# A change to a kernel

A Trainium2 kernel in raw Bass. Each change is traced through the code before it is run; then its result is given, and at the end why.

## The inputs

From the reference program:

~~~python
kernel_name = 'mk_xattn_seq_d4_seqx_r8_5ddb6a'
~~~

The reference program's inputs, by name, type and shape:

~~~text
x: float32 [16, 128, 256]
ctx_2048: float32 [16, 128, 256]
mask_BxS2_ik0: int32 [16, 128]
mask_1x1xSxS2_fc1: float32 [1, 1, 128, 128]
mask_Bx1xSxS2_ff1: float32 [16, 1, 128, 128]
L0_xattn_Wq: float32 [128, 128]
L0_xattn_Wk: float32 [128, 128]
L0_xattn_Wv: float32 [128, 128]
L0_xattn_Wo: float32 [128, 128]
L0_xattn_ln_q_g: float32 [128]
L0_xattn_ln_q_b: float32 [128]
L0_xattn_ln_kv_g: float32 [128]
L0_xattn_ln_kv_b: float32 [128]
L0_xattn_ffn_ln_g: float32 [128]
L0_xattn_ffn_ln_b: float32 [128]
L0_xattn_W1: float32 [128, 256]
L0_xattn_b1: float32 [256]
L0_xattn_W2: float32 [256, 128]
L0_xattn_b2: float32 [128]
L1_xattn_q_w: float32 [256, 256]
L1_xattn_q_b: float32 [256]
L1_xattn_kv_w: float32 [256, 512]
L1_xattn_kv_b: float32 [512]
L1_xattn_out_w: float32 [256, 256]
L1_xattn_out_b: float32 [256]
L1_xattn_postnorm_w: float32 [256]
L1_xattn_mlp_w1: float32 [256, 1024]
L1_xattn_mlp_b1: float32 [1024]
L1_xattn_mlp_w2: float32 [1024, 256]
L1_xattn_mlp_b2: float32 [256]
L2_xattn_ln1_scale: float32 [256]
L2_xattn_ln1_offset: float32 [256]
L2_xattn_wq1: float32 [256, 2048]
L2_xattn_bq1: float32 [2048]
L2_xattn_wk1: float32 [256, 2048]
L2_xattn_bk1: float32 [2048]
L2_xattn_wv1: float32 [256, 2048]
L2_xattn_bv1: float32 [2048]
L2_xattn_wo1: float32 [2048, 256]
L2_xattn_bo1: float32 [256]
L2_xattn_bias_k1: float32 [1, 1, 16, 128]
L2_xattn_bias_v1: float32 [1, 1, 16, 128]
L2_xattn_ln2_scale: float32 [256]
L2_xattn_ln2_offset: float32 [256]
L2_xattn_wq2: float32 [256, 2048]
L2_xattn_bq2: float32 [2048]
L2_xattn_wk2: float32 [256, 2048]
L2_xattn_bk2: float32 [2048]
L2_xattn_wv2: float32 [256, 2048]
L2_xattn_bv2: float32 [2048]
L2_xattn_wo2: float32 [2048, 256]
L2_xattn_bo2: float32 [256]
L2_xattn_bias_k2: float32 [1, 1, 16, 128]
L2_xattn_bias_v2: float32 [1, 1, 16, 128]
L2_xattn_ln_mlp_scale: float32 [256]
L2_xattn_ln_mlp_offset: float32 [256]
L2_xattn_w_fc1: float32 [256, 1024]
L2_xattn_b_fc1: float32 [1024]
L2_xattn_w_fc2: float32 [1024, 256]
L2_xattn_b_fc2: float32 [256]
L3_xattn_ln1_s: float32 [256]
L3_xattn_ln1_b: float32 [256]
L3_xattn_w_qkv: float32 [256, 768]
L3_xattn_b_qkv: float32 [768]
L3_xattn_w_ao: float32 [256, 256]
L3_xattn_b_ao: float32 [256]
L3_xattn_ln2_s: float32 [256]
L3_xattn_ln2_b: float32 [256]
L3_xattn_w_q: float32 [256, 256]
L3_xattn_b_q: float32 [256]
L3_xattn_w_kv: float32 [256, 512]
L3_xattn_b_kv: float32 [512]
L3_xattn_w_co: float32 [256, 256]
L3_xattn_b_co: float32 [256]
L3_xattn_ln3_s: float32 [256]
L3_xattn_ln3_b: float32 [256]
L3_xattn_w1: float32 [256, 1024]
L3_xattn_b1: float32 [1024]
L3_xattn_w2: float32 [1024, 256]
L3_xattn_b2: float32 [256]
~~~

## The kernel

This version passes the check below. Parts that the changes do not touch are left out, as marked.

~~~python
from contextlib import ExitStack
import numpy as np
import concourse.bass as bass
from concourse import mybir
F32 = mybir.dt.float32
F32R = mybir.dt.float32r
BF16 = mybir.dt.bfloat16
I32 = mybir.dt.int32
ALU = mybir.AluOpType
ACT = mybir.ActivationFunctionType
AX = mybir.AxisListType.X
P = 128
B = 16
D = 256
S = 128
H = 16
BANK = 512
SLOT = 32
# ... lines 19 to 30 left out
COL_AT = {}
# ... lines 32 to 39 left out
    def __init__(self, ap, full, free, jobs):
        self.ap, self.full, self.free, self.jobs = ap, full, free, jobs
# ... lines 42 to 44 left out
    def __init__(self, i, k, per):
        self.i, self.k, self.per = i, k, per
        self.n = i * per + k
# ... lines 48 to 116 left out
def inverse_root(pool, c, chain, at, value, out, eps, n):
    small = c.epsilons[:, 0 if eps == 1e-5 else 1:1 if eps == 1e-5 else 2].unsqueeze(1).to_broadcast([P, n, 1])
    pool.tensor_tensor(out=out, in0=value, in1=small, op=ALU.add).then_inc(chain, 1)
    pool.wait_ge(chain, at + 1)
    return pool.tensor_tensor(out=out, in0=out, in1=c.minus_half[:, 0:n].unsqueeze(2), op=ALU.pow)
def product(pe, out, left, right, start, stop):
    for n, (a, b) in enumerate(((0, 0), (1, 0), (0, 1))):
        last = pe.matmul(out, left[a], right[b], start=(start and n == 0), stop=(stop and n == 2))
# ... lines 125 to 136 left out
        def sb(n, shape, dt=F32):
            return ctx.enter_context(nc.sbuf_tensor(f"{name}_{n}", shape, dt))
        sems = []
        def sem(n):
            sems.append(ctx.enter_context(nc.semaphore(f"{name}_{n}")))
            return sems[-1]
        stats = sb("stats", [P, 2, 6])
        mean_var = sb("mean_var", [P, 2, 2])
        rstd = sb("rstd", [P, 2, 1])
        xn = sb("xn", [P, 2, D])
        psum = [ctx.enter_context(nc.psum_tensor(f"{name}_psum{i}", [P, BANK], F32)) for i in range(2)]
        turned = [Bank(psum[i], sem(f"turned_full{i}"), sem(f"turned_free{i}"), 1) for i in range(2)]
        stats_done = sem("stats_done")
        var_done = sem("var_done")
        rstd_done = sem("rstd_done")
        pool_chain = sem("pool_chain")
        xn_done = sem("xn_done")
        ctx.callback(clear_semaphores, nc, sems)
        block = ctx.enter_context(nc.Block())
        def turn(s):
            return s.i + s.k // 2 + 1
        @block.sync
        def _(sync):
            for bank in turned:
                sync.sem_inc(bank.free, 1)
        @block.gpsimd
        def _(pool):
            def period(fr, mid, _):
                if mid is not None:
                    p = mid.k % 2
                    pool.wait_ge(var_done, mid.n + 1)
                    inverse_root(pool, c, pool_chain, mid.n, mean_var[:, p:p + 1, 1:2], rstd[:, p:p + 1, :], 1e-5, 1)\
                        .then_inc(rstd_done, 1)
            pipelined3(pool, B, 2, period)
# ... lines 171 to 220 left out
        def sb(n, shape, dt=F32):
            return ctx.enter_context(nc.sbuf_tensor(f"{name}_{n}", shape, dt))
        sems = []
        def sem(n):
            sems.append(ctx.enter_context(nc.semaphore(f"{name}_{n}")))
            return sems[-1]
# ... lines 227 to 237 left out
        block = ctx.enter_context(nc.Block())
# ... lines 239 to 258 left out
        def _(pool):
            if not channels:
                for b in range(B):
                    pool.tensor_tensor(out=c.x[:, b, :], in0=c.x[:, b, :], in1=c.row(finish), op=ALU.add)\
                        .then_inc(bias_added, 1)
# ... lines 264 to 348 left out
        self.scale = scale
# ... lines 350 to 370 left out
LAYER3_SELF = Narrow("l3s", 2, 128, 128, 16, 1.0, 2, 3, 3, SCHEDULE3)
LAYER3_CROSS = Narrow("l3c", 2, 128, 128, 16, 1.0, 2, 3, 3, """
    tail1 begin0 masks stream0 begin1 stream1 score0 begin2 score1 score2 score3 stream2 tail2 parts stream3
    end turn tail3 early0 stream4 early1 stream5 blocks early2""")
def narrow_attention(c, z):
# ... lines 376 to 379 left out
    with ExitStack() as ctx:
        def sb(n, shape, dt=F32):
            return ctx.enter_context(nc.sbuf_tensor(f"{z.name}_{n}", shape, dt))
        sems = []
        def sem(n):
            sems.append(ctx.enter_context(nc.semaphore(f"{z.name}_{n}")))
            return sems[-1]
        QK = sb("QK", [P, 2, z.ct * (z.nq + z.nk)])
        QT = [QK[:, p, 0:z.ct * z.nq].rearrange("p (t q) -> p t q", t=z.ct) for p in range(2)]
        KT = [QK[:, p, z.ct * z.nq:].rearrange("p (t k) -> p t k", t=z.ct) for p in range(2)]
# ... lines 390 to 398 left out
        V = sb("V", [P, 2, z.kt, H, SLOT])
        neg_max_T = sb("neg_max_T", [P, 2, z.nq], BF16)
        width = z.ct * P
        neg_max = sb("neg_max", [P, z.qt, H])
        neg_max_bf = sb("neg_max_bf", [P, z.qt, P], BF16)
        PT = sb("PT", [P, 3, BANK])
        ctx_den = sb("ctx_den", [P, 4, z.nq])
        rden = sb("rden", [P, z.qt, H, 1])
        ctx_q = sb("ctx_q", [P, z.qt, H, z.dh])
        ctx_T = sb("ctx_T", [P, z.ct, z.nq])
# ... lines 409 to 422 left out
            stats = sb("stats", [P, 4, 6])
            mean_var = sb("mean_var", [P, 4, 2])
            rstd = sb("rstd", [P, 4, 1])
            xn = sb("xn", [P, 4, P])
# ... lines 427 to 433 left out
            ctx_in = sb("ctx_in", [P, 2, 2, S])
        if masked:
            mask_in = sb("mask_in", [P, 2, 2, S])
            mask_mul = sb("mask_mul", [P, 2, 2, S])
            mask_add = sb("mask_add", [P, 2, 2, S])
# ... lines 439 to 444 left out
        banks = [ctx.enter_context(nc.psum_tensor(f"{z.name}_psum{i}", [P, BANK], F32)) for i in range(8)]
# ... lines 446 to 448 left out
        front = group(0, "front", 2, z.early_jobs + z.score_jobs + 1)
# ... lines 450 to 460 left out
        set_up = sem("set_up")
        x_loaded = [sem(f"x_loaded{p}") for p in range(2)]
        mask_loaded = [sem(f"mask_loaded{p}") for p in range(2)]
        mask_made = sem("mask_made")
# ... lines 465 to 467 left out
        stats_done = sem("stats_done")
        var_done = sem("var_done")
        rstd_done = sem("rstd_done")
        rstd_part = sem("rstd_part")
        xn_done = sem("xn_done")
        scaled = sem("scaled")
# ... lines 474 to 479 left out
        max_done = sem("max_done")
        probs_ready = sem("probs_ready")
        rden_done = sem("rden_done")
# ... lines 483 to 488 left out
        block = ctx.enter_context(nc.Block())
# ... lines 490 to 494 left out
        def run(eng, stages):
            def period(early_step, score_step, stream_step, tail_step):
                for entry in z.schedule:
                    stage = entry.rstrip("0123456789")
                    step = {"begin": early_step, "early": early_step, "blocks": early_step,
                            "stream": stream_step, "tail": tail_step}.get(stage, score_step)
                    if stage in stages and step is not None:
                        stages[stage](step, int(entry[len(stage):] or 0))
            pipelined4(eng, B, per, period)
        N_JOB = z.early_jobs + z.score_jobs
        T, Q_JOB, K_JOB, V_JOBS = 0, (2 if l1 else 1), 1, ([3, 4] if l1 else [2])
# ... lines 506 to 657 left out
            def score(b, j):
                if masked:
                    bk, k = F(z.early_jobs + j)
                    pool.wait_ge(bk.free, bk.nth(b.n, k) + 1)
                    p = b.k % 2 if cross else 0
                    pool.tensor_tensor(out=by_head(s_biased[:, j % 2, :]), in0=by_head(s_masked[:, j % 2, :]),
                                       in1=all_heads(mask_add[:, p, 0, :]), op=ALU.add).then_inc(s_ready, 1)
# ... lines 665 to 771 left out
            def turn(b, _):
                bk, k = F(N_JOB)
                pe.wait_ge(max_done, b.times(3, 3))
                pe.wait_ge(bk.free, bk.nth(b.n, k))
                for q in range(z.qt):
                    last = pe.transpose(bk.ap[:, :].bitcast(BF16)[:, q * P:(q + 1) * P], neg_max_bf[:, q, :],
                                        c.ident_bf[:, :])
                last.then_inc(bk.full, 1)
# ... lines 780 to 880 left out
        def _(act):
# ... lines 882 to 934 left out
            def tail(b, m):
# ... lines 936 to 939 left out
                if m == CTX_T:
                    if l0:
                        last = act.activation(ctx_T[:, 0, :], bk.ap[:, 0:z.nq], ACT.Copy)
                    else:
                        name = "l1_v_b" if l1 else "l3_v_b2" if cross else "l3_v_b1"
                        for t in range(2):
                            last = act.activation(ctx_T[:, t, :], bk.ap[:, t * P:(t + 1) * P], ACT.Identity,
                                                  bias=c.col(name, t), scale=1.0)
                elif l0:
                    carry_wait(act, c)
                    if m == TAIL[-1]:
                        last = act.activation(c.nT_flat[:, bass.ds(b.n * 256, 256)], bk.ap[:, 0:256], ACT.Identity,
                                              bias=c.col("l0_ffn_b", 0), scale=c.col("l0_ffn_g", 0))
                    else:
                        last = act.activation(c.acc_flat[:, bass.ds(b.n * 256, 256)], bk.ap[:, 0:256], ACT.Copy)
                else:
                    carry_wait(act, c)
                    for t in range(2):
                        last = act.activation(c.nT[:, t, b.n, :], bk.ap[:, t * P:(t + 1) * P], ACT.Copy,
                                              scale=c.col("l1_post", t))
# ... lines 960 to 962 left out
        def _(dve):
# ... lines 964 to 993 left out
            def early(b, f):
# ... lines 995 to 999 left out
                for t in range(2 if l0 else 1):
                    kt = t if l0 else f - V_JOBS[0]
                    src = bk.ap[:, t * width:(t + 1) * width].rearrange("p (h d) -> p h d", h=H)
                    last = dve.tensor_copy(V[:, p, kt, :, 0:z.dh], src)
                last.then_inc(bk.free, 1)
            def blocks(b, _):
# ... lines 1006 to 1014 left out
            def score(b, j):
# ... lines 1016 to 1042 left out
            def turn(b, _):
                bk, k = F(N_JOB)
                dve.wait_ge(bk.full, bk.nth(b.n, k))
                dve.tensor_copy(neg_max_T[:, b.k % 2, :], bk.ap[:, :].bitcast(BF16)[:, 0:z.nq]).then_inc(bk.free, 1)
            def shift(b, n):
                bk, k = shifts[n % 2], n // 2
                dve.wait_ge(bk.full, bk.nth(b.n, k))
# ... lines 1050 to 1053 left out
                dve.tensor_tensor(out=t_shifted[:, n % 2, :], in0=t_masked[:, n % 3, :], in1=bk.ap[:, :],
                                  op=ALU.add).then_inc(bk.free, 1)
            def stream(b, n):
                if masked:
                    if n < z.turned_jobs:
                        p = b.k % 2 if cross else 0
                        bk, k = turned[n % 2], n // 2
                        dve.wait_ge(bk.full, bk.nth(b.n, k))
                        dve.tensor_tensor(out=by_head(t_masked[:, n % 3, :]), in0=by_head(bk.ap[:, :]),
                                          in1=all_heads(mask_mul[:, p, 1, :]), op=ALU.mult).then_inc(bk.free, 1)
                    if 1 <= n <= z.turned_jobs:
                        shift(b, n - 1)
                for i, cb in enumerate(context):
                    if n == (z.turned_jobs * (i + 1)) // len(context) + lag - 1:
                        dve.wait_ge(cb.full, b.n + 1)
# ... lines 1069 to 1071 left out
            def tail(b, m):
                p = b.k % 2
                bk, k = K(m)
                if m in TURN:
                    q = m - TURN[0]
                    dve.wait_ge(bk.full, bk.nth(b.n, k))
                    slots = bk.ap[:, :].rearrange("p (h s) -> p h s", h=H)
                    dve.reciprocal(rden[:, q, :, :], slots[:, :, z.dh:z.dh + 1]).then_inc(rden_done, 1)
                    dve.wait_ge(rden_done, b.times(z.qt, q + 1))
                    dve.tensor_tensor(out=ctx_q[:, q, :, :], in0=slots[:, :, 0:z.dh],
                                      in1=rden[:, q, :, :].to_broadcast([P, H, z.dh]), op=ALU.mult).then_inc(bk.free, 1)
                elif m == OUT:
                    dve.wait_ge(bk.full, bk.nth(b.n, k))
# ... lines 1085 to 1111 left out
                    else:
                        dve.tensor_tensor_reduce(out=rn[:, 0, :], in0=r[:, 0, :], in1=r[:, 0, :], scale=1.0 / D,
                                                 scalar=0.0, op0=ALU.mult, op1=ALU.add,
                                                 accum_out=mean_var_b[:, 0, 1:2]).then_inc(var_b_done, 1)
                        dve.wait_ge(rstd_b_done, b.n + 1)
                        dve.tensor_scalar(out=rn[:, 0, :], in0=r[:, 0, :], scalar1=rstd_b[:, 0, :], scalar2=None,
                                          op0=ALU.mult).then_inc(rn_done, 1)
            run(dve, {"begin": begin, "early": early, "blocks": blocks, "score": score, "parts": parts,
                                          "turn": turn, "stream": stream, "tail": tail})
class Order:
    def __init__(self, steps):
        self.steps = steps
    def place(self, *stages):
        return {step: n for n, step in enumerate(step for step in self.steps if step[0] in stages)}
    def run(self, stages):
        for stage, *at in self.steps:
            if stage in stages:
                stages[stage](*at)
# ... lines 1130 to 1135 left out
def order2():
# ... lines 1137 to 1140 left out
    steps = []
# ... lines 1142 to 1163 left out
def attention2(c):
    nc = c.nc
    order = order2()
    scale = float(P) ** -0.5
    W = S + 1
    with ExitStack() as ctx:
        def sb(n, shape, dt=F32):
            return ctx.enter_context(nc.sbuf_tensor(f"l2_{n}", shape, dt))
        sems = []
        def sem(n):
            sems.append(ctx.enter_context(nc.semaphore(f"l2_{n}")))
            return sems[-1]
# ... lines 1176 to 1180 left out
        ctx_in = c.ctx_parts
        n_in = c.n_parts
        query_bias = sb("query_bias", [P, 2, H])
        stats = sb("stats", [P, 4, 6])
        mean_var = sb("mean_var", [P, 4, 2])
        rstd = sb("rstd", [P, 4, 1])
        xn = sb("xn", [P, 4, D])
        n_full = sb("n_full", [P, 2, BANK])
        QT = sb("QT", [P, BANK])
        KT = sb("KT", [P, 4, W])
        V = c.values
        neg_max = sb("neg_max", [P, 4])
        probs = sb("probs", [P, 4, W])
        den = sb("den", [P, 4])
        rden = sb("rden", [P, 4])
        PT = sb("PT", [P, BANK])
        context = [sb(f"context_{n}", [P, BANK], F32R) for n in ("high", "low")]
        def bank(n, shape):
            return ctx.enter_context(nc.psum_tensor(f"l2_{n}_psum", shape, F32))
# ... lines 1200 to 1205 left out
        set_up = sem("set_up")
# ... lines 1207 to 1210 left out
        stats_done, var_done = sem("stats_done"), sem("var_done")
        rstd_part, rstd_done = sem("rstd_part"), sem("rstd_done")
        xn_done, x_biased, n_ready = sem("xn_done"), sem("x_biased"), sem("n_ready")
# ... lines 1214 to 1216 left out
        s_full, max_done, exp_done = sem("s_full"), sem("max_done"), sem("exp_done")
        rden_done, probs_ready = sem("rden_done"), sem("probs_ready")
# ... lines 1219 to 1221 left out
        ctx.callback(clear_semaphores, nc, sems)
        block = ctx.enter_context(nc.Block())
# ... lines 1224 to 1231 left out
        def batches(g):
            return slice(4 * g, 4 * g + 4)
# ... lines 1234 to 1236 left out
        def _(sync):
# ... lines 1238 to 1259 left out
            def value_weights(n):
# ... lines 1261 to 1263 left out
                if 2 <= n + 1 < 8:
                    sync.wait_ge(v_free, value_at["value", 4 * (n - 1) + 3, 3] + 1)
# ... lines 1266 to 1271 left out
        def _(pool):
            for a in range(2):
                at = COL_AT[f"l2_bq{a + 1}"][0]
                pool.tensor_scalar(out=query_bias[:, a, :], in0=c.cols[:, at:at + H], scalar1=scale, scalar2=None,
                                   op0=ALU.mult).then_inc(set_up, 1)
            def heads(j):
# ... lines 1278 to 1286 left out
                pool.tensor_tensor(out=low, in0=raw, in1=high.bitcast(F32), op=ALU.subtract).then_inc(heads_ready, 1)
            def value_weights(n):
# ... lines 1289 to 1291 left out
                if n >= 2:
                    pool.wait_ge(v_full, value_at["value", 4 * (n - 2) + 3, 3] + 1)
                pool.tensor_tensor(out=high, in0=value_raw[:, :], in1=c.one[:, :].to_broadcast([P, 2 * BANK]),
                                   op=ALU.mult).then_inc(value_high, 1)
# ... lines 1296 to 1301 left out
            def stats_root(n):
                pool.wait_ge(var_done, n + 1)
                inverse_root(pool, c, rstd_part, n, mean_var[:, :, 1:2], rstd[:, :, :], 1e-5, 4).then_inc(rstd_done, 1)
            def normed(n, t):
                a, g = n // 4, n % 4
                high, low = (part[:, t, batches(g), :].rearrange("p b s -> p (b s)") for part in n_in)
                pool.wait_ge(t_free, turn_at["normed", n, t] + 1)
                pool.tensor_tensor(out=low, in0=n_full[:, t, :], in1=high.bitcast(F32), op=ALU.subtract)\
                    .then_inc(n_ready, 1)
                if a < 2 and t == 1:
                    x = c.x[:, batches(g), :]
                    bias = c.row(f"l2_bo{a + 1}").unsqueeze(1).to_broadcast([P, 4, D])
                    pool.tensor_tensor(out=x, in0=x, in1=bias, op=ALU.add).then_inc(x_biased, 1)
            order.run({"heads": heads, "value_weights": value_weights, "stats": stats_root, "normed": normed})
        @block.tensor
        def _(pe):
            def weight(s, which):
                return [part[:, head_of(s) % HEAD_SLOTS, which, :] for part in head_w]
            def query(s):
# ... lines 1321 to 1330 left out
            def key(s):
                g = group(s)
                if s:
                    pe.wait_ge(k_free, s)
                for t in range(2):
                    last = product(pe, k_bank[:, :], [w[:, t * P:(t + 1) * P] for w in weight(s, 1)],
                                   [part[:, t, batches(g), :] for part in ctx_in], start=(t == 0), stop=(t == 1))
                last.then_inc(k_full, 1)
            def value(u, i):
# ... lines 1340 to 1348 left out
            def score(s):
                pe.wait_ge(q_free, s + 1)
                pe.wait_ge(k_free, s + 1)
                if s:
                    pe.wait_ge(exp_done, s)
                for i in range(4):
                    last = pe.matmul(scores[:, i // 2, i % 2, :], QT[:, i * S:(i + 1) * S], KT[:, i, :],
                                     start=True, stop=True)
                last.then_inc(s_full, 1)
            def turn(s):
                n = turn_at["turn", s]
                pe.wait_ge(probs_ready, s + 1)
                if n:
                    pe.wait_ge(t_free, n)
                for i in range(4):
                    last = pe.transpose(t_bank[:, i * S:(i + 1) * S], probs[:, i, 0:S], c.ident[:, :])
                last.then_inc(t_full, 1)
            def values_summed(s):
                u, hh = s // 4, s % 4
                pe.wait_ge(t_free, turn_at["turn", s] + 1)
                pe.wait_ge(v_free, value_at["value", u, 3] + 1)
# ... lines 1370 to 1388 left out
            def normed(n, t):
                at = turn_at["normed", n, t]
                pe.wait_ge(xn_done, n + 1)
                if at:
                    pe.wait_ge(t_free, at)
                for i in range(4):
                    last = pe.transpose(t_bank[:, i * S:(i + 1) * S], xn[:, i, t * P:(t + 1) * P], c.ident[:, :])
                last.then_inc(t_full, 1)
# ... lines 1397 to 1400 left out
        def _(act):
            act.wait_ge(set_up, 2)
            def query(s):
                act.wait_ge(q_full, s + 1)
                if s:
                    act.wait_ge(s_full, s)
                act.activation(QT[:, :], q_bank[:, :], ACT.Identity,
                               bias=query_bias[:, layer(s), head(s):head(s) + 1], scale=scale).then_inc(q_free, 1)
            def key(s):
                act.activation(KT[:, :, S:W], vector("bias_k", s).unsqueeze(1).to_broadcast([P, 4, 1]), ACT.Copy)
                act.wait_ge(k_full, s + 1)
                act.activation(KT[:, :, 0:S], k_bank[:, :].rearrange("p (i k) -> p i k", i=4), ACT.Identity,
                               bias=vector("bk", s), scale=1.0).then_inc(k_free, 1)
# ... lines 1414 to 1419 left out
            def exponents(s):
                act.wait_ge(max_done, s + 1)
                if s:
                    act.wait_ge(t_full, turn_at["turn", s - 1] + 1)
                for i in range(4):
                    last = act.activation(probs[:, i, :], scores[:, i // 2, i % 2, :], ACT.Exp,
                                          bias=neg_max[:, i:i + 1], scale=1.0, accum_out=den[:, i:i + 1])
                last.then_inc(exp_done, 1)
            def normed(n, t):
# ... lines 1429 to 1431 left out
                full = t_bank[:, :].rearrange("p (b s) -> p b s", b=4)
                act.wait_ge(t_full, turn_at["normed", n, t] + 1)
# ... lines 1434 to 1436 left out
                act.activation(n_full[:, t, :], t_bank[:, :], ACT.Identity, bias=beta, scale=gamma).then_inc(t_free, 1)
# ... lines 1438 to 1440 left out
        def _(dve):
            def stats_of(n):
# ... lines 1443 to 1447 left out
                last.then_inc(stats_done, 1)
                dve.wait_ge(stats_done, n + 1)
                for i in range(4):
                    last = dve.bn_aggr(mean_var[:, i, :], stats[:, i, :])
                last.then_inc(var_done, 1)
            def scaled(n):
                g = n % 4
                dve.wait_ge(rstd_done, n + 1)
                if n:
                    dve.wait_ge(t_full, turn_at["normed", n - 1, 1] + 1)
# ... lines 1458 to 1461 left out
                last.then_inc(xn_done, 1)
            def turn(s):
                dve.wait_ge(t_full, turn_at["turn", s] + 1)
                if s:
                    dve.wait_ge(c_full, s)
                dve.tensor_copy(PT[:, :], t_bank[:, :]).then_inc(t_free, 1)
            def maxima(s):
                dve.wait_ge(s_full, s + 1)
                dve.tensor_reduce(neg_max[:, :].rearrange("p (j i) -> p j i", j=2), scores, AX, ALU.max, negate=True)\
                    .then_inc(max_done, 1)
            def context_low(s):
                dve.wait_ge(c_high, s + 1)
                dve.scalar_tensor_tensor(out=context[1][:, :], in0=c_bank[:, :], scalar=vector("bias_v", s),
                                         in1=context[0][:, :].bitcast(F32), op0=ALU.add, op1=ALU.subtract)\
                    .then_inc(c_free, 1)
            def value(u, i):
                dve.wait_ge(v_full, value_at["value", u, i] + 1)
                if u >= 2:
                    dve.wait_ge(c_full, 4 * (u - 2) + 4)
                dve.tensor_tensor(out=V[:, u % 2, i, :], in0=v_bank[:, :], in1=value_rows[:, u // 4 % 2, 0, :],
                                  op=ALU.add).then_inc(v_free, 1)
            def add(s, half):
                dve.wait_ge(o_full, out_at["out_b" if half else "out_a", s] + 1)
                if s % 64 < 16:
                    dve.wait_ge(x_biased, layer(s) * 4 + group(s) + 1)
                b = 4 * group(s) + 2 * half
                x = c.x_flat[:, b * D:(b + 2) * D]
                dve.tensor_tensor(out=x, in0=x, in1=o_bank[:, :], op=ALU.add).then_inc(o_free, 1)
            def share(s):
                dve.wait_ge(exp_done, s + 1)
                dve.reciprocal(rden[:, :], den[:, :]).then_inc(rden_done, 1)
                dve.wait_ge(rden_done, s + 1)
                dve.tensor_tensor(out=probs[:, :, 0:S], in0=probs[:, :, 0:S],
                                  in1=rden[:, :].unsqueeze(2).to_broadcast([P, 4, S]), op=ALU.mult)\
                    .then_inc(probs_ready, 1)
# ... lines 1497 to 1502 stand in the diff
    with ExitStack() as ctx:
        def sb(n, shape, dt=F32):
            return ctx.enter_context(nc.sbuf_tensor(n, shape, dt))
        c.x_flat = sb("x", [P, B * D])
        c.x = c.x_flat[:, :].rearrange("p (b d) -> p b d", b=B)
        c.cols = sb("cols", [P, N_COLS])
        c.rows = sb("rows", [P, N_ROWS])
        c.ident = sb("ident", [P, P])
        c.ident_bf = sb("ident_bf", [P, P], BF16)
        c.ones_bf = sb("ones_bf", [P, P], BF16)
        c.minus_half = sb("minus_half", [P, 4])
        c.epsilons = sb("epsilons", [P, 2])
        c.quarter = sb("quarter", [P, 1])
        c.one = sb("one", [P, 1])
        c.waiter = sb("waiter", [P, 1])
        c.waiter_pool = sb("waiter_pool", [P, 8])
        c.waiter_act = sb("waiter_act", [P, 8])
        c.carried = 0
        c.shapes = sb("shapes", [P, 2 * H + H + 4])
        c.select = sb("select", [P, H + 4], BF16)
        c.select16 = c.select[:, 0:H]
        c.select4 = c.select[:, H:H + 4]
        def col(name, t):
            at, n = COL_AT[name]
            return c.cols[:, at + t:at + t + 1]
        def row(name):
            return c.rows[:, ROW_AT[name]:ROW_AT[name] + ROW_LEN[name]]
        def pair(name):
            return c.rows[:, ROW_AT[name]:ROW_AT[name] + 2 * S].rearrange("p (s c) -> p s c", s=2).unsqueeze(2)\
                .to_broadcast([P, 2, 2, S])
        def head_mask(dim):
            return c.shapes[:, 0:H] if dim == 8 else c.shapes[:, H:2 * H]
        c.col, c.row, c.pair, c.head_mask = col, row, pair, head_mask
        c.w = {}
        c.lasting = lambda n: ctx.enter_context(nc.semaphore(n))
        c.l1_loaded = c.lasting("l1_weights_loaded")
        c.l2_loaded = c.lasting("l2_loaded")
        c.ctx_loaded = c.lasting("ctx_loaded")
        c.ctx_high = c.lasting("ctx_high_ready")
        c.l3_loaded = c.lasting("l3_weights_loaded")
        def load_context(sync):
            for t in range(2):
                tile = dram["ctx_T"][:, t * P:(t + 1) * P, :].rearrange("b p s -> p b s")
                sync.dma_start(c.ctx_raw[:, t, :, :], tile).then_inc(c.ctx_loaded, 16)
        def split_context(dve):
            dve.wait_ge(c.ctx_loaded, 32)
# ... lines 1549 to 1553 left out
        def tokens_T(scope, name, side="left"):
            return scope.enter_context(nc.sbuf_tensor(name, [P, 2 * B * S], F32, side=side))
        def by_batch(flat):
            return flat[:, :].rearrange("p (t b s) -> p t b s", t=2, b=B)
        with ExitStack() as mid:
            with ExitStack() as two:
                with ExitStack() as early:
                    c.nT_flat = tokens_T(early, "nT_early")
                    c.nT = by_batch(c.nT_flat)
                    for name in WEIGHTS_01:
                        c.w[name] = early.enter_context(nc.sbuf_tensor(name, list(WEIGHTS_01[name]), F32))
                    with ExitStack() as first:
                        c.acc_flat = tokens_T(first, "acc")
                        with nc.sbuf_tensor("pos", [P, 4, P], F32) as pos:
                            c.pos = pos
                            load_constants(c)
                            narrow_attention(c, LAYER0)
                        mlp(c, "l0_mlp", c.w["l0_w1"], "l0_b1", c.w["l0_w2"], ACT.Gelu, P, 2 * P, "channels")
                    narrow_attention(c, LAYER1)
                    c.ctx_parts = [two.enter_context(nc.sbuf_tensor(f"ctx_{n}", [P, 2, B, S], F32R, side="right"))
                                   for n in ("high", "low")]
                    c.ctx_raw = by_batch(tokens_T(early, "ctx_raw"))
                    mlp(c, "l1_mlp", c.w["l1_w1"], "l1_b1", c.w["l1_w2"], ACT.Gelu_apprx_tanh, D, FF, "l1_b2",
                        load_ahead=load_context, beside=split_context)
                c.n_parts = [mid.enter_context(nc.sbuf_tensor(f"n_{n}", [P, 2, B, S], F32R)) for n in ("high", "low")]
                c.values = mid.enter_context(nc.sbuf_tensor("values", [P, 2, 4, BANK], F32))
                for i, (name, shape) in enumerate(WEIGHTS_2.items()):
                    c.w[name] = c.values[:, i, :, :].rearrange("p n k -> p (n k)")\
                        .rearrange("p (f n) -> p f n", f=shape[1])
                attention2(c)
            c.nT_flat = tokens_T(ctx, "nT_late", "right")
            c.nT = by_batch(c.nT_flat)
            for name in WEIGHTS_3:
# ... lines 1587 to 1595 stand in the diff
    "l0_w1": (P, 1, 2 * P), "l0_w2": (P, 2, P),
    "l1_wq": (P, 2, D), "l1_wk": (P, 2, D), "l1_wv": (P, 2, D), "l1_wo": (P, 2, D),
    "l1_w1": (P, 2, FF), "l1_w2": (P, 8, D),
}
LAYER1_WEIGHTS = [name for name in WEIGHTS_01 if name.startswith("l1")]
WEIGHTS_2 = {"l2_w1": (P, 2, FF), "l2_w2": (P, 8, D)}
WEIGHTS_3 = {
    "l3_wq": (P, 2, D), "l3_wk": (P, 2, D), "l3_wv": (P, 2, D), "l3_wao": (P, 2, D),
    "l3_wqc": (P, 2, D), "l3_wkc": (P, 2, D), "l3_wvc": (P, 2, D), "l3_wco": (P, 2, D),
    "l3_w1": (P, 2, FF), "l3_w2": (P, 8, D),
}
def positions():
    pos = np.arange(2 * P, dtype=np.float32)[:, None]
    div = np.exp(np.arange(0, P, 2, dtype=np.float32) * np.float32(-np.log(10000.0) / P)).astype(np.float32)
    ang = (pos * div).astype(np.float32)
    pe = np.zeros((2 * P, P), np.float32)
    pe[:, 0::2], pe[:, 1::2] = np.sin(ang), np.cos(ang)
    return pe
def laid_out(i):
    g = {k: np.asarray(v) for k, v in i.items()}
    a = {}
    a["x_T"] = g["x"].transpose(0, 2, 1)
    a["ctx_T"] = g["ctx_2048"].transpose(0, 2, 1)
# ... lines 1619 to 1623 left out
    a["cross_mask"] = np.stack([m, m.transpose(0, 2, 1)], 1)
    def tiles(w):
        return w.reshape(-1, P, w.shape[1]).transpose(1, 0, 2)
    kv_w = g["L1_xattn_kv_w"].reshape(D, D, 2)
# ... lines 1628 to 1679 left out
def kernel(**inputs):
# ... lines 1681 to 1684 left out
    dram = {k: nc.dram_tensor(f"in_{k}", v.shape, mybir.dt.from_np(v.dtype), kind="ExternalInput").ap()
# ... lines 1686 to 1690 left out
~~~

## The check

Each version is built for the chip and then run in the instruction-level simulator with its race detector on. The run must end, and the outputs must be finite and agree with the reference within bounds. A version can fail by a data race, a semaphore race, a deadlock, NaN or inf, wrong values, a read of memory that it has not written, or a refusal by the build. The simulator fills memory that was never written with NaN and refuses most reads of bytes that still belong to an earlier tile.

## Change 1, to the kernel above

~~~diff
--- before.py
+++ after.py
@@ -1497,6 +1497,412 @@
             order.run({"stats": stats_of, "scaled": scaled, "turn": turn, "score": maxima,
                        "context_low": context_low, "value": value, "out_a": lambda s: add(s, 0),
                        "out_b": lambda s: add(s, 1), "share": share})
+class Ring:
+    def __init__(self, banks, full, free, place):
+        self.banks, self.full, self.free, self.place = banks, full, free, place
+    def __call__(self, *job):
+        n = self.place[job]
+        i = n % len(self.banks)
+        return self.banks[i], self.full[i], self.free[i], n // len(self.banks)
+UNITS3 = 2 * B
+def order3():
+    stats_at = {n: 4 * n - 7 if n < 8 else 4 * n - 10 for n in range(12)}
+    steps = []
+    for p in range(-7, UNITS3 + 8):
+        def unit(stage, behind, *rest):
+            if 0 <= p - behind < UNITS3:
+                steps.append((stage, p - behind, *rest))
+        def quad(stage, s):
+            if 0 <= s < 4 * UNITS3:
+                steps.append((stage, s // 4, s % 4))
+        def projection(stage, ahead, t):
+            n = (p + ahead) // 4
+            if (p + ahead) % 4 == 0 and 0 <= n < 8:
+                steps.append((stage, n, t))
+        def norm(stage, behind, *rest):
+            steps.extend((stage, n, *rest) for n, at in stats_at.items() if at == p - behind)
+        for k in range(4):
+            s = 4 * p + k
+            quad("score", s)
+            quad("turn", s - 2)
+            quad("bias", s)
+            if k == 0:
+                unit("out", 2)
+                unit("blocks", -1, 0)
+                projection("query", 4, 0)
+                projection("key", 3, 0)
+                norm("normed", 2, 0)
+                norm("scaled", 1)
+            if k == 1:
+                unit("context", 1)
+                projection("query", 4, 1)
+                projection("key", 3, 1)
+                norm("normed", 2, 1)
+            if k == 2:
+                unit("value", -1)
+                unit("untangle", 1)
+                unit("blocks", -1, 1)
+                norm("stats", 0)
+            if k == 3:
+                unit("share", 1)
+                unit("context_T", 1)
+            quad("probs", s)
+    return Order(steps)
+def attention3(c):
+    nc = c.nc
+    order = order3()
+    QUADS = 4 * UNITS3
+    with ExitStack() as ctx:
+        def sb(n, shape, dt=F32):
+            return ctx.enter_context(nc.sbuf_tensor(f"l3_{n}", shape, dt))
+        sems = []
+        def sem(n):
+            sems.append(ctx.enter_context(nc.semaphore(f"l3_{n}")))
+            return sems[-1]
+        mask_in = sb("mask_in", [P, 3, S])
+        mask_mul = sb("mask_mul", [P, 3, S])
+        mask_add = sb("mask_add", [P, 3, S])
+        ctx_in = sb("ctx_in", [P, 2, 2, 4, S])
+        stats = sb("stats", [P, 4, 6])
+        mean_var = sb("mean_var", [P, 4, 2])
+        rstd = sb("rstd", [P, 4, 1])
+        xn = sb("xn", [P, 4, D])
+        QT = sb("QT", [P, 2, 2, BANK])
+        KT = sb("KT", [P, 2, 2, BANK])
+        blocks = sb("blocks", [P, 3, 8, S])
+        V = sb("V", [P, 2, H, SLOT])
+        product_of = sb("product", [P, 2, 4, S])
+        probs = sb("probs", [P, 3, 4, S])
+        neg_max = sb("neg_max", [P, 3, 4])
+        den = sb("den", [P, 2, H])
+        rden = sb("rden", [P, H, 1])
+        PT = sb("PT", [P, 4, BANK])
+        slots = sb("slots", [P, BANK])
+        ctx_q = sb("ctx_q", [P, H, 16])
+        ctx_T = sb("ctx_T", [P, 2, S])
+        banks = [ctx.enter_context(nc.psum_tensor(f"l3_psum{i}", [P, BANK], F32)) for i in range(8)]
+        def ring(at, n, what, *stages):
+            return Ring(banks[at:at + n], [sem(f"{what}{i}_full") for i in range(n)],
+                        [sem(f"{what}{i}_free") for i in range(n)], order.place(*stages))
+        front = ring(0, 2, "front", "normed", "query", "key", "value")
+        score_ring = ring(2, 2, "score", "score")
+        turn_ring = ring(4, 2, "turn", "turn")
+        context_ring = ring(6, 1, "context", "context")
+        back = ring(7, 1, "back", "untangle", "context_T", "out")
+        set_up = sem("set_up")
+        mask_loaded = [sem(f"mask_loaded{i}") for i in range(3)]
+        mask_made = sem("mask_made")
+        ctx_loaded = [sem(f"ctx_loaded{i}") for i in range(2)]
+        stats_done, var_done = sem("stats_done"), sem("var_done")
+        rstd_part, rstd_done = sem("rstd_part"), sem("rstd_done")
+        xn_done, x_biased = sem("xn_done"), sem("x_biased")
+        blocks_done, max_done, exp_done = sem("blocks_done"), sem("max_done"), sem("exp_done")
+        rden_done = sem("rden_done")
+        ctx.callback(clear_semaphores, nc, sems)
+        block = ctx.enter_context(nc.Block())
+        def is_cross(u):
+            return u >= B
+        def mask_slot(u):
+            return u % 2 if is_cross(u) else 2
+        def block_at(u, j):
+            n = 2 * u + j // 2
+            return n, n % 3
+        def batches(n):
+            return slice(4 * (n % 4), 4 * (n % 4) + 4)
+        def filled(eng, ring_, *job):
+            _, full, _, k = ring_(*job)
+            eng.wait_ge(full, k + 1)
+        def emptied(eng, ring_, *job):
+            _, _, free, k = ring_(*job)
+            eng.wait_ge(free, k + 1)
+        @block.sync
+        def _(sync):
+            def load_mask(u):
+                src = c.dram["cross_mask"][u - B, 0] if is_cross(u) else c.dram["self_mask"][0]
+                sync.dma_start(mask_in[:, mask_slot(u), :], src).then_inc(mask_loaded[mask_slot(u)], 16)
+            def load_ctx(g):
+                for t in range(2):
+                    src = c.dram["ctx_T"][4 * g:4 * g + 4, t * P:(t + 1) * P, :].rearrange("b p s -> p b s")
+                    sync.dma_start(ctx_in[:, g % 2, t, :, :], src).then_inc(ctx_loaded[g % 2], 16)
+            load_mask(0)
+            for g in range(2):
+                load_ctx(g)
+            for u in range(B, B + 2):
+                load_mask(u)
+            def value(u):
+                if is_cross(u) and u % 4 == 3 and u // 4 < 6:
+                    filled(sync, front, "value", u)
+                    load_ctx(u // 4 - 2)
+            def bias(u, j):
+                if is_cross(u) and j == 3 and u + 2 < UNITS3:
+                    sync.wait_ge(mask_made, 2 * (u - B + 2))
+                    load_mask(u + 2)
+            order.run({"value": value, "bias": bias})
+        @block.gpsimd
+        def _(pool):
+            pool.memset(V[:, :, :, :], 0.0).then_inc(set_up, 1)
+            def make_mask(u):
+                i = mask_slot(u)
+                n = u - B if is_cross(u) else 0
+                pool.wait_ge(mask_loaded[i], 16 * (n // 2 + 1))
+                if is_cross(u) and n >= 2:
+                    pool.wait_ge(max_done, 4 * (u - 2) + 4)
+                pool.tensor_scalar(out=mask_mul[:, i, :], in0=mask_in[:, i, :], scalar1=-0.25, scalar2=None,
+                                   op0=ALU.mult)
+                pool.tensor_scalar(out=mask_add[:, i, :], in0=mask_in[:, i, :], scalar1=-10000.0, scalar2=10000.0,
+                                   op0=ALU.mult, op1=ALU.add).then_inc(mask_made, 1)
+            make_mask(0)
+            def stats_root(n):
+                pool.wait_ge(var_done, n + 1)
+                inverse_root(pool, c, rstd_part, n, mean_var[:, :, 1:2], rstd[:, :, :], 1e-5, 4).then_inc(rstd_done, 1)
+            def normed(n, t):
+                if n < 8 and t == 0:
+                    pool.wait_ge(xn_done, n + 1)
+                    x = c.x[:, batches(n), :]
+                    bias = c.row("l3_co_b" if n >= 4 else "l3_ao_b").unsqueeze(1).to_broadcast([P, 4, D])
+                    pool.tensor_tensor(out=x, in0=x, in1=bias, op=ALU.add).then_inc(x_biased, 1)
+            def make_blocks(u, t):
+                n, i = block_at(u, 2 * t)
+                g, at = u // 4, u % 4 * S
+                emptied(pool, front, "query", g, t)
+                if n >= 3:
+                    filled(pool, score_ring, "score", (n - 3) // 2, 1 + 2 * ((n - 3) % 2))
+                pool.tensor_tensor(out=blocks[:, i, :, :],
+                                   in0=QT[:, g % 2, t, at:at + S].unsqueeze(1).to_broadcast([P, 8, S]),
+                                   in1=c.head_mask(16)[:, 8 * t:8 * t + 8].unsqueeze(2).to_broadcast([P, 8, S]),
+                                   op=ALU.mult).then_inc(blocks_done, 1)
+                if t == 1 and is_cross(u + 1) and u + 1 < UNITS3:
+                    make_mask(u + 1)
+            order.run({"stats": stats_root, "normed": normed, "blocks": make_blocks})
+        @block.tensor
+        def _(pe):
+            pe.wait_ge(set_up, 1)
+            pe.wait_ge(c.l3_loaded, 16 * len(WEIGHTS_3))
+            def weight(u, which):
+                return c.w[f"l3_w{which}" + ("c" if is_cross(u) else "")]
+            def claim(ring_, *job):
+                bank, full, free, k = ring_(*job)
+                if k:
+                    pe.wait_ge(free, k)
+                return bank, full
+            def source(u):
+                g = u // 4 % 4
+                return ctx_in[:, g % 2, :, :, :] if is_cross(u) else c.nT[:, :, 4 * g:4 * g + 4, :]
+            def source_ready(u):
+                g = u // 4 % 4
+                if is_cross(u):
+                    pe.wait_ge(ctx_loaded[g % 2], 32 * (g // 2 + 1))
+            def normed(n, t):
+                pe.wait_ge(xn_done, n + 1)
+                bank, full = claim(front, "normed", n, t)
+                for i in range(4):
+                    last = pe.transpose(bank[:, i * S:(i + 1) * S], xn[:, i, t * P:(t + 1) * P], c.ident[:, :])
+                last.then_inc(full, 1)
+            def query(n, t):
+                emptied(pe, front, "normed", n, 0)
+                emptied(pe, front, "normed", n, 1)
+                bank, full = claim(front, "query", n, t)
+                for k in range(2):
+                    last = pe.matmul(bank[:, :], weight(4 * n, "q")[:, k, t * P:(t + 1) * P], c.nT[:, k, batches(n), :],
+                                     start=(k == 0), stop=(k == 1))
+                last.then_inc(full, 1)
+            def key(n, t):
+                source_ready(4 * n)
+                bank, full = claim(front, "key", n, t)
+                for k in range(2):
+                    last = pe.matmul(bank[:, :], weight(4 * n, "k")[:, k, t * P:(t + 1) * P], source(4 * n)[:, k, :, :],
+                                     start=(k == 0), stop=(k == 1))
+                last.then_inc(full, 1)
+            def value(u):
+                source_ready(u)
+                bank, full = claim(front, "value", u)
+                for k in range(2):
+                    last = pe.matmul(bank[:, 0:D], source(u)[:, k, u % 4, :], weight(u, "v")[:, k, :],
+                                     start=(k == 0), stop=(k == 1))
+                last.then_inc(full, 1)
+            def score(u, j):
+                n, i = block_at(u, j)
+                g, t, at = u // 4, j // 2, u % 4 * S
+                pe.wait_ge(blocks_done, n + 1)
+                if u % 4 == 0:
+                    emptied(pe, front, "key", g, t)
+                bank, full = claim(score_ring, "score", u, j)
+                for m in range(4):
+                    last = pe.matmul(bank[:, m * S:(m + 1) * S], blocks[:, i, j % 2 * 4 + m, :],
+                                     KT[:, g % 2, t, at:at + S], start=True, stop=True)
+                last.then_inc(full, 1)
+            def turn(u, j):
+                pe.wait_ge(exp_done, 4 * u + j + 1)
+                bank, full = claim(turn_ring, "turn", u, j)
+                for m in range(4):
+                    last = pe.transpose(bank[:, m * S:(m + 1) * S], probs[:, (4 * u + j) % 3, m, :], c.ident[:, :])
+                last.then_inc(full, 1)
+            def context(u):
+                emptied(pe, front, "value", u)
+                for j in range(4):
+                    emptied(pe, turn_ring, "turn", u, j)
+                bank, full = claim(context_ring, "context", u)
+                for j in range(4):
+                    for m in range(4):
+                        last = pe.matmul(bank[m * SLOT:(m + 1) * SLOT, j * S:(j + 1) * S], V[:, u % 2, 4 * j + m, :],
+                                         PT[:, j, m * S:(m + 1) * S], start=True, stop=True)
+                last.then_inc(full, 1)
+            def untangle(u):
+                emptied(pe, context_ring, "context", u)
+                bank, full = claim(back, "untangle", u)
+                for j in range(4):
+                    last = pe.transpose(bank[:, j * P:(j + 1) * P], slots[:, j * S:(j + 1) * S], c.ident[:, :])
+                last.then_inc(full, 1)
+            def context_T(u):
+                emptied(pe, back, "untangle", u)
+                bank, full = claim(back, "context_T", u)
+                for t in range(2):
+                    last = pe.transpose(bank[:, t * S:(t + 1) * S],
+                                        ctx_q[:, 8 * t:8 * t + 8, :].rearrange("p h d -> p (h d)"), c.ident[:, :])
+                last.then_inc(full, 1)
+            def out(u):
+                emptied(pe, back, "context_T", u)
+                bank, full = claim(back, "out", u)
+                w = c.w["l3_wco" if is_cross(u) else "l3_wao"]
+                for t in range(2):
+                    last = pe.matmul(bank[:, 0:D], ctx_T[:, t, :], w[:, t, :], start=(t == 0), stop=(t == 1))
+                last.then_inc(full, 1)
+            order.run({"normed": normed, "query": query, "key": key, "value": value, "score": score, "turn": turn,
+                       "context": context, "untangle": untangle, "context_T": context_T, "out": out})
+        @block.scalar
+        def _(act):
+            def bias(name, u, t):
+                return c.col(f"l3_{name}_b{2 if is_cross(u) else 1}", t)
+            def normed(n, t):
+                bank, full, free, k = front("normed", n, t)
+                a = n // 4 + 1
+                act.wait_ge(full, k + 1)
+                if 4 <= n < 8:
+                    filled(act, front, "value", 4 * (n - 4) + 3)
+                if n >= 8:
+                    filled(act, front, "query", n - 4, 1)
+                act.activation(c.nT[:, t, batches(n), :], bank[:, :].rearrange("p (b s) -> p b s", b=4), ACT.Identity,
+                               bias=c.col(f"l3_ln{a}_b", t), scale=c.col(f"l3_ln{a}_g", t)).then_inc(free, 1)
+            def query(n, t):
+                bank, full, free, k = front("query", n, t)
+                act.wait_ge(full, k + 1)
+                if n >= 2:
+                    act.wait_ge(blocks_done, 8 * (n - 2) + 8)
+                act.activation(QT[:, n % 2, t, :], bank[:, :], ACT.Identity, bias=bias("q", 4 * n, t), scale=1.0)\
+                    .then_inc(free, 1)
+            def key(n, t):
+                bank, full, free, k = front("key", n, t)
+                act.wait_ge(full, k + 1)
+                if n >= 2:
+                    filled(act, score_ring, "score", 4 * (n - 2) + 3, 3)
+                act.activation(KT[:, n % 2, t, :], bank[:, :], ACT.Identity, bias=bias("k", 4 * n, t), scale=1.0)\
+                    .then_inc(free, 1)
+            def turn(u, j):
+                if j % 2 == 0:
+                    bank, full, free, k = turn_ring("turn", u, j)
+                    act.wait_ge(full, k + 1)
+                    if u:
+                        filled(act, context_ring, "context", u - 1)
+                    act.activation(PT[:, j, :], bank[:, :], ACT.Copy).then_inc(free, 1)
+            def exponents(u, j):
+                s = 4 * u + j
+                act.wait_ge(max_done, s + 1)
+                if u >= 2 and j == 0:
+                    act.wait_ge(rden_done, u - 1)
+                for m in range(4):
+                    p = probs[:, s % 3, m, :]
+                    h = 4 * j + m
+                    last = act.activation(p, p, ACT.Exp, bias=neg_max[:, s % 3, m:m + 1], scale=-1.0,
+                                          accum_out=den[:, u % 2, h:h + 1])
+                last.then_inc(exp_done, 1)
+            def context(u):
+                bank, full, free, k = context_ring("context", u)
+                act.wait_ge(full, k + 1)
+                if u:
+                    filled(act, back, "untangle", u - 1)
+                act.activation(slots[:, :], bank[:, :], ACT.Copy).then_inc(free, 1)
+            def context_T(u):
+                bank, full, free, k = back("context_T", u)
+                act.wait_ge(full, k + 1)
+                if u:
+                    filled(act, back, "out", u - 1)
+                for t in range(2):
+                    last = act.activation(ctx_T[:, t, :], bank[:, t * S:(t + 1) * S], ACT.Identity, bias=bias("v", u, t),
+                                          scale=1.0)
+                last.then_inc(free, 1)
+            order.run({"normed": normed, "query": query, "key": key, "turn": turn, "probs": exponents,
+                       "context": context, "context_T": context_T})
+        @block.vector
+        def _(dve):
+            dve.wait_ge(set_up, 1)
+            def stats_of(n):
+                if n >= 4:
+                    emptied(dve, back, "out", 4 * (n - 4) + 3)
+                for i in range(4):
+                    last = dve.bn_stats(stats[:, i, :], c.x[:, n % 4 * 4 + i, :])
+                last.then_inc(stats_done, 1)
+                dve.wait_ge(stats_done, n + 1)
+                for i in range(4):
+                    last = dve.bn_aggr(mean_var[:, i, :], stats[:, i, :])
+                last.then_inc(var_done, 1)
+            def scaled(n):
+                dve.wait_ge(rstd_done, n + 1)
+                if n:
+                    filled(dve, front, "normed", n - 1, 1)
+                for i in range(4):
+                    last = dve.scalar_tensor_tensor(out=xn[:, i, :], in0=c.x[:, n % 4 * 4 + i, :],
+                                                    scalar=mean_var[:, i, 0:1], in1=rstd[:, i, :].to_broadcast([P, D]),
+                                                    op0=ALU.subtract, op1=ALU.mult)
+                last.then_inc(xn_done, 1)
+            def value(u):
+                bank, full, free, k = front("value", u)
+                dve.wait_ge(full, k + 1)
+                if u >= 2:
+                    filled(dve, context_ring, "context", u - 2)
+                dve.tensor_copy(V[:, u % 2, :, 0:16], bank[:, 0:D].rearrange("p (h d) -> p h d", h=H)).then_inc(free, 1)
+            def score(u, j):
+                bank, full, free, k = score_ring("score", u, j)
+                if j == 0:
+                    dve.wait_ge(mask_made, max(u - B, 0) + 1 + is_cross(u))
+                dve.wait_ge(full, k + 1)
+                dve.tensor_tensor(out=product_of[:, j % 2, :, :], in0=bank[:, :].rearrange("p (m k) -> p m k", m=4),
+                                  in1=mask_mul[:, mask_slot(u), :].unsqueeze(1).to_broadcast([P, 4, S]), op=ALU.mult)\
+                    .then_inc(free, 1)
+            def bias(u, j):
+                s = 4 * u + j
+                emptied(dve, score_ring, "score", u, j)
+                if s >= 3:
+                    filled(dve, turn_ring, "turn", (s - 3) // 4, (s - 3) % 4)
+                for m in range(4):
+                    last = dve.tensor_tensor_reduce(out=probs[:, s % 3, m, :], in0=product_of[:, j % 2, m, :],
+                                                    in1=mask_add[:, mask_slot(u), :], scale=1.0, scalar=3.0e38,
+                                                    op0=ALU.add, op1=ALU.min, accum_out=neg_max[:, s % 3, m:m + 1])
+                last.then_inc(max_done, 1)
+            def turn(u, j):
+                if j % 2 == 1:
+                    bank, full, free, k = turn_ring("turn", u, j)
+                    dve.wait_ge(full, k + 1)
+                    if u:
+                        filled(dve, context_ring, "context", u - 1)
+                    dve.tensor_copy(PT[:, j, :], bank[:, :]).then_inc(free, 1)
+            def share(u):
+                bank, full, free, k = back("untangle", u)
+                dve.wait_ge(exp_done, 4 * u + 4)
+                dve.reciprocal(rden[:, :, 0], den[:, u % 2, :]).then_inc(rden_done, 1)
+                dve.wait_ge(full, k + 1)
+                dve.wait_ge(rden_done, u + 1)
+                if u:
+                    filled(dve, back, "context_T", u - 1)
+                dve.tensor_tensor(out=ctx_q[:, :, :], in0=bank[:, :].rearrange("p (h d) -> p h d", h=H)[:, :, 0:16],
+                                  in1=rden[:, :, :].to_broadcast([P, H, 16]), op=ALU.mult).then_inc(free, 1)
+            def out(u):
+                bank, full, free, k = back("out", u)
+                dve.wait_ge(full, k + 1)
+                dve.wait_ge(x_biased, u // 4 + 1)
+                x = c.x[:, u % B, :]
+                dve.tensor_tensor(out=x, in0=x, in1=bank[:, 0:D], op=ALU.add).then_inc(free, 1)
+            order.run({"stats": stats_of, "scaled": scaled, "value": value, "score": score, "bias": bias, "turn": turn,
+                       "share": share, "out": out})
 def build(nc, dram, out):
     c = Chip()
     c.nc, c.dram, c.out = nc, dram, out
@@ -1587,9 +1993,7 @@
                 c.w[name] = ctx.enter_context(nc.sbuf_tensor(name, list(WEIGHTS_3[name]), F32, side="right"))
             mlp(c, "l2_mlp", c.w["l2_w1"], "l2_b1", c.w["l2_w2"], ACT.Gelu, D, FF, "l2_b2",
                 lambda sync: load_weights(sync, c, WEIGHTS_3, c.l3_loaded), c.n_parts)
-        narrow_attention(c, LAYER3_SELF)
-        narrow_attention(c, LAYER3_CROSS)
-        norm_transposed(c, "l3_norm3", "l3_ln3_g", "l3_ln3_b")
+        attention3(c)
         mlp(c, "l3_mlp", c.w["l3_w1"], "l3_b1", c.w["l3_w2"], ACT.Gelu_apprx_tanh, D, FF, "l3_b2")
 WEIGHTS_01 = {
     "l0_wq": (P, 1, P), "l0_wk": (P, 1, P), "l0_wv": (P, 1, P), "l0_wo": (P, 1, P),
~~~

### Trace

1. The diff, hunk by hunk.
   - Hunk 1 adds `Ring`, which maps a job to (bank, full, free, trip).
   - Hunk 1 adds `order3`, which lists the steps for p from -7 to 39.
   - Hunk 1 adds `attention3`, with new SBUF buffers, eight PSUM banks in five rings (2, 2, 2, 1, 1), new semaphores (`mask_loaded`, `mask_made`, `ctx_loaded`, `blocks_done`, `max_done` and others) and programs for sync, gpsimd, PE, ACT and DVE.
   - Hunk 2 replaces two `narrow_attention` calls and `norm_transposed` with `attention3(c)`.

2. PSUM rings. `banks[at:at + n]` covers 0-1, 2-3, 4-5, 6 and 7, eight banks of 2 KiB, which is all of PSUM. `claim` waits `free >= k` for trip k of the same bank, so each fill follows the drain of the previous one. `context` writes `bank[m * SLOT:(m + 1) * SLOT, j * S:(j + 1) * S]` with `start=True, stop=True`. Sixteen such groups share one bank, four per quadrant. The Trainium skill's PSUM page says `first_mm` clears bits and not data, and none of these groups accumulates across matmuls, so no sum is lost.

3. Could `V` be read unwritten in columns 16 to 31? `pool.memset(V[:, :, :, :], 0.0).then_inc(set_up, 1)` fills all of it, and both PE and DVE begin with `wait_ge(set_up, 1)`. DVE writes only columns 0:16. This read is covered.

4. The `probs` and `neg_max` slots are s % 3. `bias` at s >= 3 waits for the fill of turn s-3, and `turn` itself waits `exp_done >= 4 * u + j + 1`. So slot 0 at s = 3 is rewritten after exponent 0 and transpose 0. `product_of[:, j % 2]` is written and read by DVE, with `emptied(dve, score_ring, "score", u, j)` between write and read. No gap here.

5. `blocks` slots: n = 2u + j//2, slot n % 3. For n = 3 (u = 1, t = 1) the wait is `score` of unit 0, j = 1, the last reader of block 0. For n = 4 it is unit 0, j = 3. These are right. `QT` is guarded by `blocks_done >= 8 * (n - 2) + 8`, and each unit gives 2, so four units give 8. `KT` is guarded by the fill of the last score of group n-2. Both counts match.

6. The sign of the softmax. `mask_mul` is -0.25 times the mask and `mask_add` is 10000 - 10000 times the mask, so the sum is the negated score. `op1=ALU.min` with start 3.0e38 gives the negated maximum, and `scale=-1.0` with bias `neg_max` gives exp(score - max). The arithmetic is consistent.

7. Mask counts, one increment per mask. In `make_mask` the `mask_mul` instruction carries no increment. Only `mask_add` ends in `.then_inc(mask_made, 1)`. `make_mask(0)` brings the value to 1. `make_blocks(u, 1)` calls `make_mask(u + 1)` for u = 15 to 30, so masks 16, 17, 18 bring 2, 3, 4, and mask 31 brings 17.
   The score wait is `max(u - B, 0) + 1 + is_cross(u)`: 1 for u < 16, 2 for u = 16, 3 for u = 17. This agrees.

8. Does the sync wait agree with the same counts? `bias` on sync runs `sync.wait_ge(mask_made, 2 * (u - B + 2))` and then `load_mask(u + 2)`. At u = 16 the wait is for 4. Value 4 is given by `make_mask(18)`.
   That call has n = 2, i = 0 and waits `mask_loaded[0] >= 16 * (2 // 2 + 1)` = 32. The initial loads give slot 0 only 16, from `load_mask(16)`. The second 16 must come from `load_mask(18)`, which sync issues only after its wait for 4.
   So sync holds at `mask_made` = 3 and gpsimd holds at `mask_loaded[0]` = 16.

9. Could another line break this cycle? `mask_made` has no other increment in `attention3`, and `mask_loaded[0]` is raised only by `load_mask`, all on the sync program. The preloads are `load_mask(0)` into slot 2, then 16 into slot 0 and 17 into slot 1. Nothing supplies the missing 16. For u = 29 the wait would be 30, above the total of 17. The hold does not depend on timing.

10. What follows the hold? gpsimd stops inside `make_blocks(17, 1)`, after block n = 35. Block n = 36 of unit 18 is never made, so PE stops at `pe.wait_ge(blocks_done, n + 1)` for score (18, 0), and DVE and ACT run dry behind it.

11. A second place: `scaled` on DVE waits for PE's fill of `normed(n - 1, 1)`. `stats_at[7]` = 21 and `stats_at[8]` = 22, so `scaled(8)` and `normed(7, 1)` both stand at p = 23, k = 0 and k = 1.
    PE's `context(22)` precedes `normed(7, 1)` at k = 1 and waits for turn (22, 3), s = 91, to be emptied. DVE empties it at p = 23, k = 1, after `scaled(8)`. DVE therefore waits for PE and PE for DVE. This is a second closed cycle, reached later than step 8's.

12. Races ahead of unit 16. Each `x` add waits `x_biased >= u // 4 + 1`, and the pool bias add waits `xn_done >= n + 1`, after the normalising reads. `nT` for n = 4 to 7 waits for `value` 4(n-4)+3, the last self-attention reader of that group. `ctx_q`, `slots`, `ctx_T` and `PT` each wait for the prior reader's full count. `den` slot u % 2 is reused at u >= 2 after `rden_done >= u - 1`. No unordered pair appears in these.

13. Operand legality. gpsimd touches only SBUF, among it masks, `V`, `QT`, `blocks`, `x`, `mean_var`, `rstd`. DVE takes one PSUM input per instruction, as in `score`, `share` and `out`. `bank` slices for `context` start at partitions 0, 32, 64 and 96. PE waits for `l3_loaded` before any weight. The full SBUF total cannot be formed, since the other tenants are partly left out.

14. Weighing. Two closed waits were found, and the earlier one is certain on every schedule: the sync wait expects two increments per mask where `make_mask` gives one. No race, illegal operand or unwritten read shows before it. The forecast is a hang in the second mask reload of the cross-attention units, with instructions waiting on one another for ever.

Verdict before the run: it deadlocks (chance of passing: 3 in 100).

### Result

The version deadlocked.

~~~text
DeadlockException: Deadlock detected!
simulate(): machine quiescent with 5 timeline(s) still parked — deadlock:
  Core 0: PL waits for SP, SP waits for PL.
  The program has branches, so an instruction said to be still to come may never run.
  Core 0: PL is stuck at I-22068 (EventSemaphore, just before kernel.py:1650): l3_mask_loaded0 (Sem161) is 16 and must be >= 32. SP I-21881 (DMACopy, kernel.py:1622) would add 16, but SP is stuck at it; 6 more instructions would add to it.
  Core 0: SP is stuck at I-21881 (DMACopy, kernel.py:1622): l3_mask_made (Sem158) is 3 and must be >= 4. PL I-22070 (TensorScalarPtr, kernel.py:1652) would add 1, but comes 2 instructions after I-22068, where PL is stuck; 13 more instructions would add to it.
  Core 0: ACT is stuck at I-26034 (EventSemaphore, just before kernel.py:1806): l3_turn0_full (Sem170) is 35 and must be >= 36. PE I-23954 (Matmult, kernel.py:1738) would add 1, but comes 9 instructions after I-23944, where PE is stuck; 28 more instructions would add to it.
  Core 0: PE is stuck at I-23944 (EventSemaphore, just before kernel.py:1731): l3_blocks_done (Sem211) is 36 and must be >= 37. PL I-22073 (TensorTensor, kernel.py:1670) would add 1, but comes 4 instructions after I-22068, where PL is stuck; 27 more instructions would add to it.
  Core 0: DVE is stuck at I-27582 (EventSemaphore, just before kernel.py:1868): l3_mask_made (Sem158) is 3 and must be >= 4. PL I-22070 (TensorScalarPtr, kernel.py:1652) would add 1, but comes 2 instructions after I-22068, where PL is stuck; 13 more instructions would add to it.
~~~

## Trying a fix

Step 8 found this: `l3_mask_made` is 3 against SP's 4, and `l3_mask_loaded0` is 16 against PL's 32. Sync must wait only for mask `u`, count `u - B + 2`. Step 11's later cycle needs `scaled(8)` placed after `normed(7, 1)`, so norm 8 starts one period later.

~~~diff
--- before.py
+++ after.py
@@ -1507,5 +1507,5 @@
 UNITS3 = 2 * B
 def order3():
-    stats_at = {n: 4 * n - 7 if n < 8 else 4 * n - 10 for n in range(12)}
+    stats_at = {n: 4 * n - 7 if n < 8 else 4 * n - 9 for n in range(12)}
     steps = []
     for p in range(-7, UNITS3 + 8):
@@ -1636,5 +1636,5 @@
             def bias(u, j):
                 if is_cross(u) and j == 3 and u + 2 < UNITS3:
-                    sync.wait_ge(mask_made, 2 * (u - B + 2))
+                    sync.wait_ge(mask_made, u - B + 2)
                     load_mask(u + 2)
             order.run({"value": value, "bias": bias})
~~~

At u = 16 sync now needs 2, which `make_mask(16)` supplies, and at u = 29 it needs 15 of 17. The final norms start at p = 23, 27, 31 and 35, so `scaled(8)` stands at 24, after `normed(7, 1)` at 23, and the last `normed` at 37 stays inside the range ending at 39. Neither edit takes space. The remaining risk is a race or wrong value in the cross-attention units, most of which the hang kept from running. Chance of passing: 85 in 100.

The patched version passed the check.

The patched version passed, in the simulator and not on a chip. The sync edit cures the hang: mask `u` being made is all that the refill of its `mask_in` slot needs. The `stats_at` edit gives up one period of lead for each of the last four norms. Moving `scaled` later within its period is another place to mend that. No run tested either hunk alone, so the need for the second rests on the printed order.

## Why change 1 failed

A wait whose only remaining increments lie behind a wait that depends on it never ends. The code and the message decide it here. The replaced `narrow_attention` calls had `mask_loaded` and `mask_made` semaphores of their own, and the lines that wait on most of them are left out; the two counts that close this cycle come with the change. A chip would hang too; the Trainium skill's hang page names unsatisfiable semaphore waits as a cause.

The trace in hindsight. The forecast of a deadlock was right, and steps 7 to 9 decided it.

Step 10 is false for one engine: "DVE and ACT run dry behind it". DVE is stuck on `mask_made` itself, at `score` (18, 0); ACT does wait behind PE.

Step 14 is false: "the second mask reload". The held `load_mask(18)` is the first reload after the preloads.

Step 11's second cycle follows from the printed order, but the failing version never ran past the first hang, so no run showed it. The patched version lacks it: `stats(8)` moves to p = 23, which puts `scaled(8)` at p = 24, after `normed(7, 1)`.

To carry over. When a kernel adds a counted handshake that refills a buffer, count the increments per item at the producer and compare every waiter's formula at the first refill. Then check whether the increment still missing lies behind the refill itself.
